# A change to a kernel

A Trainium2 kernel in raw Bass. Each change is traced through the code before it is run; then its result is given, and at the end why.

## The inputs

From the reference program:

~~~python
kernel_name = 'mk_gps_d1_gnn_r8_5b1157'
~~~

The reference program's inputs, by name, type and shape:

~~~text
x: float32 [1250, 768]
src: int32 [40000]
dst: int32 [40000]
edge_type_3: int32 [40000]
L0_gnn_W1: float32 [3, 768, 768]
L0_gnn_q1: float32 [768, 4]
L0_gnn_k1: float32 [768, 4]
L0_gnn_b1: float32 [768]
L0_gnn_W2: float32 [3, 768, 768]
L0_gnn_q2: float32 [768, 1]
L0_gnn_k2: float32 [768, 1]
L0_gnn_b2: float32 [768]
L0_mix_W_qkv: float32 [768, 2304]
L0_mix_b_qkv: float32 [2304]
L0_mix_W_out: float32 [768, 768]
L0_mix_b_out: float32 [768]
L0_ffn_weight_t: int8 [768, 768]
L0_ffn_bias: float32 [768]
~~~

## The kernel

This version passes the check below. Parts that the changes do not touch are left out, as marked.

~~~python
from contextlib import ExitStack
import concourse.bass as bass
from concourse import mybir
F32 = mybir.dt.float32
F16 = mybir.dt.float16
BF16 = mybir.dt.bfloat16
I32 = mybir.dt.int32
I8 = mybir.dt.int8
U16 = mybir.dt.uint16
ALU = mybir.AluOpType
ACT = mybir.ActivationFunctionType
AX = mybir.AxisListType
ds = bass.ds
P = 128
N = 1250
D = 768
E = 40000
R = 3
# ... lines 19 to 21 left out
NB = -(-N // P)
NPAD = NB * P
# ... lines 24 to 74 left out
def build(nc, x, src, dst, et, W1, q1, k1, b1, W2, q2, k2, b2, Wqkv, bqkv, Wo, bo, wf, bf, W1t, W2t, out):
    ctx = ExitStack()
    with ctx:
        def sem(name):
            return ctx.enter_context(nc.semaphore(name))
        base = 16512
        used = [base]
        def keep(name, shape, dt, size):
            n = size
            for s in shape[1:]:
                n *= s
            t = nc.alloc_sbuf_tensor_at(name, shape, dt, offset=used[0])
            used[0] += -(-n // 32) * 32
            return t
        def place(name, shape, dt, offset):
            return nc.alloc_sbuf_tensor_at(name, shape, dt, offset=base + KEEP + -(-offset // 32) * 32)
        ident = keep("ident", [P, P], F32, 4)
        ident16 = keep("ident16", [P, P], F16, 2)
        identb = keep("identb", [P, P], BF16, 2)
        pat = keep("pat", [P, QN], U16, 2)
        iota_l = keep("iota_l", [P, P], F16, 2)
        neg_w = keep("neg_w", [P, NWN], F32, 4)
        kcol = keep("kcol", [P, NB, 2 * R * H], F32, 4)
        kcol_leak = keep("kcol_leak", [P, NB, R * H], F32, 4)
        mkt = keep("mkt", [P, H, NW], F32, 4)
        stat = keep("stat", [P, 2, 2, 6], F32, 4)
        mv = keep("mv", [P, 2, 2], F32, 4)
        rstd = keep("rstd", [P, 2, 1], F32, 4)
        bq_col = keep("bq_col", [P, K6], F32, 4)
        cst = keep("cst", [P, 4 + K6], F32, 4)
        vare = keep("vare", [P, 2, 1], F32, 4)
        fmv = keep("fmv", [P, NDB, 2], F32, 4)
        frstd = keep("frstd", [P, NDB, 1], F32, 4)
        tick = keep("tick", [P, 2], F32, 4)
        ones = keep("ones", [P, P], F32, 4)
        tabrow = keep("tabrow", [1, NTAB], I32, 4)
        wqk_hi = keep("wqk_hi", [P, K6, 2 * R * H], F16, 2)
        wqk_lo = keep("wqk_lo", [P, K6, 2 * R * H], F16, 2)
        wqk2_hi = keep("wqk2_hi", [P, K6, 2 * R], F16, 2)
        wqk2_lo = keep("wqk2_lo", [P, K6, 2 * R], F16, 2)
        codeT = keep("codeT", [P, NTP], F32, 4)
        sloT = keep("sloT", [P, NTP], F32, 4)
        zrow = keep("zrow", [P, 8], F16, 2)
        bcol = keep("bcol", [P, K6], F32, 4)
        bres = keep("bres", [P, K6], F32, 4)
        bsplit = keep("bsplit", [P, 3, K6], BF16, 2)
        ocol = keep("ocol", [P, K6], F32, 4)
        o2col = keep("o2col", [P, K6], F32, 4)
        osplit = keep("osplit", [P, 3, K6], BF16, 2)
        bq1 = keep("bq1", [P, K6], F32, 4)
        nbq = keep("nbq", [P, K6], F32, 4)
        bone = keep("bone", [2 * 3, P], BF16, 2)
        assert used[0] <= base + KEEP, used
        xt_hi = place("xt_hi", [P, K6, NPAD], F16, 0)
        xt_lo = place("xt_lo", [P, K6, NPAD], F16, 15360)
        wst = [place(f"wst{j}", [P, K6, CW], F32, 30720 + 9216 * j) for j in range(2)]
        w_hi = [place(f"w_hi{j}", [P, K6, CW], F16, 49152 + 4608 * j) for j in range(2)]
        w_lo = [place(f"w_lo{j}", [P, K6, CW], F16, 58368 + 4608 * j) for j in range(2)]
        X = place("X", [P, NB, D], F32, 67584)
# ... lines 134 to 139 stand in the diff
        yt_hi = place("yt_hi", [P, K6, NPAD], F16, 159984)
        yt_lo = place("yt_lo", [P, K6, NPAD], F16, 159984 + 15360)
        q_m = [place(f"q_m{j}", [P, RG], F32, 70656 + 1280 * j) for j in range(NRG)]
        kvd = place("kvd", [P, K6, AW], F32, 134144)
# ... lines 144 to 236 left out
        ps = ctx.enter_context(nc.psum_tensor("ps", [P, 8, 512], F32))
# ... lines 238 to 255 left out
        def sub(t, i):
            v = t[:, ds(i, 1)]
# ... lines 258 to 260 left out
            return v.rearrange(f"p o {' '.join(names)} -> p (o {names[0]}) {' '.join(names[1:])}")
        consts_done = sem("consts_done")
        x_in = [sem(f"x_in{p}") for p in range(NB // 2)]
        bias_in = sem("bias_in")
        st_done = sem("st_done")
# ... lines 266 to 271 stand in the diff
        tl_done = sem("tl_done")
        w_in = [sem(f"w_in{j}") for j in range(2)]
        w_hi_done = sem("w_hi_done")
        w_lo_done = sem("w_lo_done")
        g_done = sem("g_done")
# ... lines 277 to 314 left out
        tab_io = sem("tab_io")
# ... lines 316 to 319 left out
        pat_done = sem("pat_done")
# ... lines 321 to 409 left out
        def store_window(sp, w, stage, u):
            sp.wait_ge(ct_ev, w + 2)
            sp.dma_start(ct_d[:, ds(w, 1), :].rearrange("p o n -> p (o n)"), stage[u][:, :]).then_inc(ct_out[u], 16)
# ... lines 413 to 483 left out
        def _(sp):
            for p in range(NB // 2 - 1):
                sp.dma_start(X[:, 2 * p:2 * p + 2, :], x[2 * p * P:(2 * p + 2) * P, :].rearrange("(b p) d -> p b d", p=P)).then_inc(x_in[p], 16)
            sp.dma_start(X[:, NB - 2, :], x[(NB - 2) * P:(NB - 1) * P, :]).then_inc(x_in[NB // 2 - 1], 16)
            sp.wait_ge(consts_done, 1)
            sp.dma_start(X[0:TAIL, NB - 1, :], x[(NB - 1) * P:N, :]).then_inc(x_in[NB // 2 - 1], 16)
# ... lines 490 to 504 left out
            sp.dma_start(tab_d.rearrange("o w -> w o"), tabi[:, :]).then_inc(tab_io, 16)
            sp.wait_ge(tab_io, 16)
            sp.dma_start(tabrow[:, :], tab_d[:, :]).then_inc(tab_io, 16)
# ... lines 508 to 662 left out
            def weights_piece2(m, k):
                sp.dma_start(wst[m % 2][:, ds(k, 1), :], CH2[m][:, ds(k, 1), :]).then_inc(w_in[m % 2], 16)
            for m in range(2 * R):
# ... lines 666 to 672 left out
                def block_pair(m, ii):
                    if M2_0 <= m < M2_0 + 3:
                        for jw in range(2):
                            w = 2 * (NB // 2 * (m - M2_0) + ii) + jw
                            sp.wait_ge(mk2_step, 2 * w + 1)
                            sp.dma_start(mb2[jw][0:WK, :], mb_d[ds(w, 1), :, :].rearrange("o p n -> (o p) n")).then_inc(mb_in[jw], 16)
# ... lines 679 to 683 left out
                    if m == M2_0 + 3:
                        for u in range(2):
                            b = 2 * ii + u
                            sp.dma_start(x2[0][:, ds(b, 1), 0:2 * D], x2_d[0, ds(b, 1), :, :].rearrange("b p n -> p b n")).then_inc(x2_in[0], 16)
# ... lines 688 to 729 left out
        def _(pool):
            pool.memset(X[:, NB - 1, :], 0.0).then_inc(consts_done, 1)
            pool.memset(ident[:, :], 0.0)
            pool.memset(ones[:, :], 1.0)
            pool.memset(cst[:, 0:1], 1e-5)
            pool.memset(cst[:, 1:2], -0.5)
            pool.memset(cst[:, 2:3], -MAGIC)
            pool.memset(cst[:, 4:4 + K6], 0.0)
            pool.memset(cst[:, 3:4], -BIG).then_inc(consts_done, 1)
            pool.wait_ge(consts_done, 2)
            pool.affine_select(out=ident[:, :], in_=ident[:, :], compare_op=ALU.not_equal, fill=1.0, base=0,
                               pattern=[[-1, P]], channel_multiplier=1).then_inc(consts_done, 1)
            pool.wait_ge(consts_done, 3)
            pool.tensor_copy(ident16[:, :], ident[:, :]).then_inc(consts_done, 1)
# ... lines 744 to 757 left out
            pool.affine_select(out=bone[:, :], in_=bone[:, :], compare_op=ALU.is_gt, fill=4992.0, base=-2, pattern=[[0, P]], channel_multiplier=1)
            pool.tensor_copy(identb[:, :], ident[:, :]).then_inc(consts_done, 1)
            def rstd_part(j, n, mean_var, out, rows=P):
                pool.wait_ge(mv_done, n + 1)
                pool.tensor_tensor(vare[0:rows, j, :], mean_var[0:rows, 1:2], cst[0:rows, 0:1], ALU.add).then_inc(vare_done, 1)
                pool.wait_ge(vare_done, n + 1)
# ... lines 764 to 770 stand in the diff
            pool.tensor_scalar(qkn[:, :, :, :], qkn[:, :, :, :], SPLIT, None, ALU.mult).then_inc(qk_ready, 1)
            pool.tensor_scalar(qkn2[:, :, :], qkn2[:, :, :], SPLIT, None, ALU.mult).then_inc(qk_ready, 1)
            pool.wait_ge(qk_ready, 66)
            pool.tensor_copy(qk_hi[:, :, :, :], qkn[:, :, :, :]).then_inc(qk_ready, 1)
            pool.tensor_copy(qk2_hi[:, :, :], qkn2[:, :, :]).then_inc(qk_ready, 1)
            pool.wait_ge(qk_ready, 68)
            pool.tensor_tensor(qk_lo[:, :, :, :], qkn[:, :, :, :], qk_hi[:, :, :, :], ALU.subtract).then_inc(qk_ready, 1)
            pool.tensor_tensor(qk2_lo[:, :, :], qkn2[:, :, :], qk2_hi[:, :, :], ALU.subtract).then_inc(qk_ready, 1)
# ... lines 779 to 781 left out
            pool.tensor_tensor(nbq[:, :], cst[:, 4:4 + K6], bq_col[:, :], ALU.subtract).then_inc(bq_done, 1)
# ... lines 783 to 786 left out
            pool.tensor_tensor(o2col[:, :], ocol[:, :], osplit[:, 0, :], ALU.subtract).then_inc(ob_step, 1)
# ... lines 788 to 790 left out
            pool.tensor_tensor(ocol[:, :], o2col[:, :], osplit[:, 1, :], ALU.subtract).then_inc(ob_step, 1)
# ... lines 792 to 795 left out
            pool.tensor_tensor(bres[:, :], bcol[:, :], bsplit[:, 0, :], ALU.subtract).then_inc(bf_step, 1)
# ... lines 797 to 799 left out
            pool.tensor_tensor(bcol[:, :], bres[:, :], bsplit[:, 1, :], ALU.subtract).then_inc(bf_step, 1)
# ... lines 801 to 823 left out
            pool.memset(xt_hi[:, :, ND:NPAD], 0.0)
# ... lines 825 to 830 left out
            def p_low(g, r, ss):
                for j in range(2):
# ... lines 833 to 835 left out
                    pool.tensor_tensor(pl2[j][:, 0:GW], p2[j][:, :], ph2[j][:, 0:GW], ALU.subtract).then_inc(plo_done, 1)
# ... lines 837 to 840 left out
            for g in range(NG):
                for r in range(R):
                    if g < NG - 1 or r == 0:
                        with pool.Fori(1 if g == 0 and r == 0 else 0, NB // 2) as ss:
                            p_low(g, r, ss)
                    else:
                        for ss in range(NB // 2):
                            p_low(g, r, ss)
                            for b in stats_of(r, ss):
                                rstd_part(b % 2, NB + b, fmv[:, b, :], frstd[:, b, :], DB)
            for b in range(NDB - 2, NDB):
                rstd_part(b % 2, NB + b, fmv[:, b, :], frstd[:, b, :], DB)
        @block.scalar
        def _(act):
            def w_hi_part(c):
                act.wait_ge(w_in[c % 2], 16 * loads_to(c))
# ... lines 857 to 871 stand in the diff
            def window_out(w, bank, stage, u, stored):
                act.wait_ge(ct_cnt, w + 1)
                act.wait_ge(ct_out[u], 16 * stored + 16)
                act.activation(stage[u][:, :].rearrange("p (q n) -> p q n", q=2), ps[:, bank:bank + 2, 0:QH], ACT.Copy).then_inc(ct_ev, 1)
            for c in range(2):
                with act.Fori(0, NB // 2) as ii:
                    for j in range(2):
# ... lines 879 to 881 left out
                        act.activation(ev_m[j][:, :], ev_t[j][:, :], ACT.Relu, scale=-1.0).then_inc(kv_m, 1)
                        act.wait_ge(kv_m, n + 1)
                        act.activation(ev_m[j][:, :], ev_m[j][:, :], ACT.Exp, scale=-1.0).then_inc(kv_e, 1)
                        if c == 1:
                            window_out(W_K + 2 * ii + j, 2 * j, cb, j, ii)
                w_hi_part(c + 2)
            for c in range(2):
                with act.Fori(0, NB // 2) as ii:
# ... lines 890 to 892 left out
                w_hi_part(c + 4)
# ... lines 894 to 898 left out
            def wt_high(t):
# ... lines 900 to 902 left out
                act.activation(wt_hi[t % 3][:, :], wt[t % 6][:, :], ACT.Copy, scale=SPLIT).then_inc(wt_hi_done, 1)
            act.wait_ge(bq_done, 1)
            for c in range(2):
                for fb in range(3):
# ... lines 907 to 912 left out
                    for g in range(NRG):
# ... lines 914 to 917 left out
                        act.activation(q_m[g][:, :], ps[:, g, 0:RG], ACT.Relu, bias=nbq[:, q:q + 1], scale=-1.0).then_inc(q_mm, 1)
                        act.wait_ge(q_mm, n + 1)
                        act.activation(q_m[g][:, :], q_m[g][:, :], ACT.Exp, scale=-1.0).then_inc(q_ee, 1)
                    late_out(wa + QW - 1)
                w_hi_part(C_O + c)
            for i in range(NB):
                for hf in range(2):
                    act.wait_ge(y_tr, 2 * i + hf + 1)
                    act.activation(yt_hi[:, 3 * hf:3 * hf + 3, i * P:(i + 1) * P], ps[:, 2 + hf, 0:3 * P].rearrange("p (k n) -> p k n", k=3),
                                   ACT.Copy).then_inc(y_hi, 1)
                for w in block_windows(i):
                    late_out(w)
                if i == 2:
                    act.wait_ge(wt_used, WT_TILES)
                    act.activation(wqk_hi[:, :, :], ps[:, 4, 0:K6 * 2 * R * H].rearrange("p (k n) -> p k n", k=K6), ACT.Copy, scale=SPLIT ** -2).then_inc(wqk_step, 1)
                    act.activation(wqk2_hi[:, :, :], ps[:, 5, 0:K6 * 2 * R].rearrange("p (k n) -> p k n", k=K6), ACT.Copy, scale=SPLIT ** -2).then_inc(wqk_step, 1)
            for g, (b0, b1) in enumerate(ROWS):
                act.wait_ge(kr_done, g + 1)
                act.activation(kq[:, b0 * P:b1 * P], ps[0:2 * R * H, g, 0:(b1 - b0) * P], ACT.Copy).then_inc(kr_out, 1)
            act.wait_ge(kc_free, 1)
            act.activation(kcol_leak[:, :, :], kcol[:, :, R * H:2 * R * H], ACT.Copy, scale=0.2).then_inc(kl_done, 1)
            act.sem_inc(ev_out[0], 16)
            act.sem_inc(ev_out[1], 16)
            def node_values(n):
# ... lines 942 to 944 left out
                act.activation(kbc[0:WK, h, :].rearrange("p (q n) -> p q n", q=3), ps[0:WK, b:b + 3, 0:ND // 3], ACT.Copy).then_inc(kb_done, 1)
            node_values(0)
            node_values(1)
            def xr_part(n):
                if n % NB == 0 and n == 2 * NB:
                    act.wait_ge(g_free, 6 * NB + 2)
                if n >= 2 * NB:
                    act.wait_ge(ev_out[n % 2], 16 * ((n - 2 * NB) // 2) + 16)
                    act.wait_ge(g_done, 4 * NB + n + 1)
                    act.activation(ev[n % 2][:, :], ps[:, 6 + n % 2, 0:CW], ACT.Copy).then_inc(g_free, 1)
                if n % NB == NB - 1 and n // NB + 2 < 2 * R + 2:
                    w_hi_part(C_O + n // NB + 2)
            def mask(w):
# ... lines 958 to 964 left out
                act.activation(mt[w % 2][:, :, :].rearrange("p a (u k) -> p u a k", u=2),
                               CT[:, 2 * w:2 * w + 2, :, :, :].rearrange("p u a r d -> p u a (r d)"),
                               ACT.Relu, bias=cst[:, 3:4], scale=BIG).then_inc(mt_done, 1)
            def mask_out(w):
# ... lines 969 to 973 left out
                act.activation(mb[w % 2][0:WK, :], psb[0:WK, o:o + ND], ACT.Copy).then_inc(mb_done, 1)
# ... lines 975 to 986 left out
            for n in range(S1 // PM, NE):
# ... lines 988 to 992 left out
                if 0 <= j < 2:
                    act.activation(tb[j][:, :], qbc[0][:, 1, :], ACT.Exp, bias=kcol_leak[:, j, 0:1]).then_inc(y_exp, 1)
                elif 2 <= j < 4:
                    act.activation(vb_f[j - 2][:, :], qbc[0][:, 0, :], ACT.Exp, bias=kcol[:, j - 2, R * H:R * H + 1]).then_inc(x_done, 1)
            def head_tail(h, step):
                b0, b1 = PARTS[step // 3]
                if step % 3 == 0:
# ... lines 1000 to 1002 left out
                    act.activation(he_e[0:DB, b0:b1, :], he_m[0:DB, b0:b1, :], ACT.Relu, scale=-1.0).then_inc(hx_step, 1)
                elif step % 3 == 1:
                    act.wait_ge(hx_step, 6 * h + step)
                    act.activation(he_e[0:DB, b0:b1, :], he_e[0:DB, b0:b1, :], ACT.Exp, scale=-1.0).then_inc(hx_step, 1)
                else:
                    act.activation(he[0:DB, b0:b1, 0:HD], he_m[0:DB, b0:b1, :], ACT.Relu).then_inc(hx_step, 1)
            def head_sums(h):
# ... lines 1010 to 1012 left out
                for b0, b1 in PARTS:
                    bank = bank_of(h, b0)
                    act.activation(he[0:DB, b0:b1, :].rearrange("p (a b) n -> p a (b n)", b=2), ps[0:DB, bank:bank + (b1 - b0) // 2, 0:2 * (HD + 1)],
                                   ACT.Copy).then_inc(he_done, 1)
            def pair(i, ss, sums_of=None):
                a, n = i % R * H + i // R, i * NB + 2 * ss
                for j in range(2):
                    act.wait_ge(v_step, n + j + 1)
                    act.activation(tb[j][:, :], qbc[i % 2][:, 1, :], ACT.Exp, bias=sub(kcol_leak, 2 * ss + j)[:, a:a + 1]).then_inc(y_exp, 1)
                if sums_of is not None:
                    head_sums(sums_of)
                for j in range(2):
                    act.wait_ge(p_done, n + j + 1)
                    act.activation(vb[j][:, :], qbc[i % 2][:, 0, :], ACT.Exp, bias=sub(kcol, 2 * ss + j)[:, R * H + a:R * H + a + 1]).then_inc(x_done, 1)
# ... lines 1027 to 1044 left out
            def ht_hi(hf, k0, k1):
                for k in range(k0, k1):
                    b, n = BLOCKS[k], hf * NDB + k
                    act.wait_ge(tr_done, 2 * NB + n + 1)
                    act.activation(xt_hi[:, 3 * hf:3 * hf + 3, b * DB:(b + 1) * DB],
                                   ps[:, n % 4, 0:3 * DB].rearrange("p (k n) -> p k n", k=3), ACT.Copy).then_inc(th_done, 1)
# ... lines 1051 to 1056 left out
            for g, (b0, b1) in enumerate(ROWS):
                act.wait_ge(kr_done, len(ROWS) + g + 1)
                act.activation(kq2[:, b0 * P:b1 * P], ps[0:2 * R, g, 0:(b1 - b0) * P], ACT.Copy).then_inc(kr_out, 1)
            act.wait_ge(kc_free, 2)
            act.activation(kcol_leak[:, :, 0:R], kcol[:, :, R:2 * R], ACT.Copy, scale=0.2).then_inc(kl_done, 1)
            w_hi_part(C_2 + 1)
            def x2_hi(m, ii):
                for j in range(2):
# ... lines 1065 to 1067 left out
                    act.activation(ev2[j][:, 1, :], ps[:, 6 + j, 0:CW], ACT.Copy).then_inc(xr_hi, 1)
# ... lines 1069 to 1073 left out
            def p_hi(g, r, ss):
                n = U2 + (g * R + r) * NB + 2 * ss
                for j in range(2):
                    act.wait_ge(p_done, n + j + 3)
                    act.wait_ge(mm_done, n + j + 1)
                    act.activation(ph2[j][:, 0:GW], p2[j][:, :], ACT.Copy).then_inc(phi_done, 1)
            for m in range(2 * R):
                c = C_2 + m + 1
                if 1 <= m < 2 * R - 1:
                    with act.Fori(0, 3) as ii:
# ... lines 1084 to 1086 left out
                        act.activation(w_hi[c % 2][:, ds(2 * ii, 2), :], wst[c % 2][:, ds(2 * ii, 2), :], ACT.Copy).then_inc(w_hi_done, 1)
# ... lines 1088 to 1099 left out
            def transposed(b):
# ... lines 1101 to 1103 left out
                act.activation(fqt[b % 2][:, :, 0:DB], ps16[:, b % 2 if b >= 2 else 6 + b, 0:K6 * DB].rearrange("p (k n) -> p k n", k=K6), ACT.Copy).then_inc(f_cp, 1)
            def quantised(b):
                act.wait_ge(f_step, 3 * b + 3)
                act.activation(fq[b][0:DB, :], fn[b % 2][0:DB, :], ACT.Identity, bias=cst[0:DB, 2:3]).then_inc(fq_done, 1)
            for g in range(NG):
                for r in range(R):
# ... lines 1110 to 1112 left out
                    else:
                        for ss in range(NB // 2):
                            exponentials2(g, r, ss)
                            if 1 <= ss <= 3:
                                act.wait_ge(wf_in, 16)
                                k2 = slice(2 * ss - 2, 2 * ss)
                                act.activation(wf16[:, k2, :], wf8[:, k2, :].bitcast(I8), ACT.Copy).then_inc(wf_done, 1)
# ... lines 1120 to 1130 left out
        def _(dve):
            dve.sem_inc(tl_done, 4)
# ... lines 1133 to 1136 left out
            def tables(k):
                if k == 0:
# ... lines 1139 to 1143 left out
                    dve.scalar_tensor_tensor(e_key[0:rest, 2, :], e_flt[0:rest, 2, 1, :], 3.0, e_flt[0:rest, 2, 2, :], ALU.mult, ALU.add).then_inc(e_step, 1)
# ... lines 1145 to 1155 left out
                elif k == 1:
# ... lines 1157 to 1168 left out
                    for rows, c in edges:
                        dve.tensor_tensor(e_code[0:rows, c, :], e_blk[0:rows, c, :], e_key[0:rows, c, :], ALU.add)
                        last = dve.scalar_tensor_tensor(e_lo[0:rows, c, :], e_blk[0:rows, c, :], -float(P) / A_STEP, e_flt[0:rows, c, 0, :], ALU.mult, ALU.add)
                    last.then_inc(blk_done, 1)
                    dve.wait_ge(consts_done, 5)
                    dve.tensor_copy(pat[:, :], patf[:, :]).then_inc(pat_done, 1)
# ... lines 1175 to 1180 left out
                elif k == 3:
# ... lines 1182 to 1185 left out
                    dve.scalar_tensor_tensor(ovl[:, :], srow[:, 1, :], wlo[:, 0:1], wrk[:, :], ALU.is_ge, ALU.mult).then_inc(e_row, 1)
                    dve.wait_ge(e_row, 3)
                    dve.scalar_tensor_tensor(srow[:, 0, :], ovl[:, :], -1000.0, tix[:, 1, :], ALU.mult, ALU.add)
                    dve.tensor_tensor(srow[:, 1, :], ovl[:, :], tix[:, 0, :], ALU.mult).then_inc(e_row, 1)
                    dve.wait_ge(e_row, 4)
                    dve.tensor_reduce(tab[:, 3:4], srow[:, 0, :], AX.X, ALU.min)
                    dve.tensor_reduce(tab[:, 4:5], srow[:, 1, :], AX.X, ALU.max).then_inc(e_row, 1)
                elif k == 4:
# ... lines 1194 to 1196 left out
                    dve.tensor_tensor(tab[:, 5:6], tab[:, 4:5], tab[:, 0:1], ALU.subtract).then_inc(e_base, 1)
# ... lines 1198 to 1200 left out
                    dve.tensor_scalar(tab[:, 7:8], tab[:, 6:7], 1.0 / TM, MAGIC, ALU.mult, ALU.add).then_inc(e_base, 1)
                    dve.wait_ge(e_base, 4)
                    dve.tensor_scalar(tab[:, 1:2], tab[:, 7:8], MAGIC, None, ALU.subtract).then_inc(e_row, 1)
                    dve.wait_ge(e_tr, 2)
                    dve.wait_ge(e_row, 6)
                    dve.scalar_tensor_tensor(tab[:, 6:7], tab[:, 1:2], 512.0, tab[:, 0:1], ALU.mult, ALU.add)
# ... lines 1207 to 1209 left out
            def row_stats(src, j, n, mean_var, rows=P):
                for hf in range(2):
                    dve.bn_stats(stat[0:rows, j, hf, :], src[0:rows, hf * CW:(hf + 1) * CW]).then_inc(st_done, 1)
                dve.wait_ge(st_done, 2 * n + 2)
                dve.memset(tick[:, j:j + 1], 0.0)
                dve.bn_aggr(mean_var[0:rows, :], stat[0:rows, j, :, :].rearrange("p a b -> p (a b)")).then_inc(mv_done, 1)
# ... lines 1216 to 1222 stand in the diff
                    for hf in range(2):
                        lo_half(2 * p + j, j, hf)
            for p in range(NB // 2):
                dve.wait_ge(x_in[p], 16 if p < NB // 2 - 1 else 32)
                for j in range(2):
# ... lines 1228 to 1238 stand in the diff
                dve.tensor_scalar(oh_q[0:ET, u, :], pat[0:ET, :], codes[:, k:k + 1], neg_w[0:ET, ds(w, 1)], ALU.subtract, ALU.is_equal)
                return dve.tensor_scalar(oh_p[0:ET, u, :], iota_l[0:ET, :], slots[:, k:k + 1], None, ALU.is_equal)
            def one_hots(w, tile0, count, first):
                tf = nc.s_assert_within(tile0, 0, NT - 1, skip_runtime_bounds_check_because="the table holds first tiles of 0 to NT - 1")
                codes, slots = codeT[0:ET, ds(tf, TF)], sloT[0:ET, ds(tf, TF)]
# ... lines 1244 to 1248 left out
                with dve.Fori(0, count) as jj:
                    n1 = dve.snap(first + jj + 1)
                    t0 = dve.snap(nc.s_assert_within(tf + TM * jj + TF, TF, NTP - TM, skip_runtime_bounds_check_because="tile0 + TF + TM * count <= NTP for every window of the table"))
                    more, more_slots = codeT[0:ET, ds(t0, TM)], sloT[0:ET, ds(t0, TM)]
# ... lines 1253 to 1256 left out
            def w_lo_part(c):
# ... lines 1258 to 1261 left out
                dve.tensor_tensor(w_lo[c % 2][:, :, :], wst[c % 2][:, :, :], w_hi[c % 2][:, :, :], ALU.subtract).then_inc(w_lo_done, 1)
            def count_part(w):
                one_hots(w, *window(dve, w))
            def k_sum(c, n, j):
                dve.wait_ge(g_done, n + 1)
                dve.wait_ge(kv_out, n + 1)
                dve.tensor_tensor(ev_t[j][:, :], ps[:, 6 + j, 0:CW], bk_bc[:, c * CW:(c + 1) * CW], ALU.add).then_inc(g_free, 1)
            def k_part(c, n, j, k_block):
# ... lines 1270 to 1275 stand in the diff
                for j in range(2):
                    k_sum(0, 2 * p + j, j)
                if p < 3:
                    tables(2 + p)
                for j in range(2):
# ... lines 1281 to 1289 stand in the diff
                        of_w = window(dve, W_K + 2 * ii + j + 1)
                        k_sum(1, NB + 2 * ii + j, j)
                        one_hots(W_K + 2 * ii + j + 1, *of_w)
                    for j in range(2):
                        k_part(1, NB + 2 * ii + j, j, sub(KF, 2 * ii + j))
                if i0 == 0:
                    w_lo_part(2)
            for c in range(2):
                for i0, i1 in ((0, 1), (1, NB // 2)):
                    with dve.Fori(i0, i1) as ii:
# ... lines 1300 to 1307 left out
                    if i0 == 0:
                        w_lo_part(3 + c)
            count_part(W_S + 1)
            count_part(W_S + 2)
# ... lines 1312 to 1321 left out
            def wt_low(t, k):
                dve.wait_ge(wt_hi_done, t + 1)
                dve.scalar_tensor_tensor(wt_lo[k % 3][:, :], wt[k][:, :], SPLIT, wt_hi[k % 3][:, :], ALU.mult, ALU.subtract).then_inc(wt_lo_done, 1)
            def query_block(q):
                wa = W_Q + QW * q
                for k in range(K6):
                    wt_low(6 * q + k, k)
                    if k in (1, 3, 4)[:QW - 1]:
                        count_part(wa + (1, 3, 4).index(k) + 1)
# ... lines 1331 to 1335 left out
                count_part(wa + QW)
# ... lines 1337 to 1362 left out
            for i in range(NB):
                if i + 1 < NB:
                    normalised(i + 1)
                for hf in range(2):
                    dve.wait_ge(y_hi, 2 * i + hf + 1)
                    dve.tensor_tensor(yt_lo[:, 3 * hf:3 * hf + 3, i * P:(i + 1) * P], ps[:, 2 + hf, 0:3 * P].rearrange("p (k n) -> p k n", k=3),
                                      yt_hi[:, 3 * hf:3 * hf + 3, i * P:(i + 1) * P], ALU.subtract).then_inc(y_lo, 1)
# ... lines 1370 to 1372 left out
                if i == 3:
                    dve.wait_ge(wqk_step, 2)
                    dve.scalar_tensor_tensor(wqk_lo[:, :, :], ps[:, 4, 0:K6 * 2 * R * H].rearrange("p (k n) -> p k n", k=K6), SPLIT ** -2, wqk_hi[:, :, :],
                                             ALU.mult, ALU.subtract).then_inc(wqk_step, 1)
                    dve.scalar_tensor_tensor(wqk2_lo[:, :, :], ps[:, 5, 0:K6 * 2 * R].rearrange("p (k n) -> p k n", k=K6), SPLIT ** -2, wqk2_hi[:, :, :],
                                             ALU.mult, ALU.subtract).then_inc(wqk_step, 1)
# ... lines 1379 to 1390 left out
            for w in range(NW):
# ... lines 1392 to 1394 left out
                for k, h in enumerate(range(H - 1, -1, -1)):
# ... lines 1396 to 1403 left out
                    dve.tensor_tensor_reduce(out=tt_junk[k][0:WK, :], in0=kbc[0:WK, h, :], in1=mb[w % 2][0:WK, :], scale=1.0, scalar=2 * BIG,
                                             op0=ALU.subtract, op1=ALU.max, accum_out=mkt[0:WK, h, w:w + 1]).then_inc(mk_step, 1)
                if w in LO_AT:
                    w_lo_part(C_X + LO_AT.index(w))
            def softmax_tables(t0, nh, tr_count, q_sem, q_count, mr, qr, al, al2, mx, mx2, tq):
# ... lines 1409 to 1419 left out
                dve.scalar_tensor_tensor(al2[0:NW, :, :, :].rearrange("p a b c -> p (a b c)"), flat, 0.2, flat, ALU.mult, ALU.max).then_inc(t_step, 1)
# ... lines 1421 to 1425 left out
                dve.scalar_tensor_tensor(mx[0:NW, :, :], mx2[0:NW, :, :], 1e-2 * BIG, mx2[0:NW, :, :], ALU.is_gt, ALU.mult).then_inc(t_step, 1)
                dve.wait_ge(t_step, t0 + 8)
                tv = tq[0:NW, :, :, :].rearrange("p s (r h) d -> p s r h d", r=R)
                for r in range(R):
                    dve.tensor_tensor(tv[:, 0, r, :, :], qv[:, r, :, :], mx[0:NW, :, :], ALU.subtract).then_inc(t_step, 1)
                    dve.scalar_tensor_tensor(tv[:, 1, r, :, :], qv[:, r, :, :], 0.2, mx[0:NW, :, :], ALU.mult, ALU.subtract).then_inc(t_step, 1)
# ... lines 1432 to 1470 left out
            def weights_pair(i, ss, vb=vb):
# ... lines 1472 to 1477 left out
                for j in range(2):
                    dve.wait_ge(v_step, n + j + 3)
                    dve.wait_ge(mm_done, n + j + 1)
                    dve.scalar_tensor_tensor(pf[j][:, 0:ND].rearrange("p (w d) -> p w d", d=WN), vb[j][:, :].rearrange("p (w d) -> p w d", d=WN), 2.0,
                                             CT[:, :, ds(2 * ss + j, 1), r, :].rearrange("p w o d -> p w (o d)"),
                                             ALU.min, ALU.mult).then_inc(p_done, 1)
# ... lines 1484 to 1501 left out
            def ht_lo(hf, k0, k1):
                for k in range(k0, k1):
                    b, n = BLOCKS[k], hf * NDB + k
                    dve.wait_ge(th_done, 2 * NB + n + 1)
                    dve.tensor_tensor(xt_lo[:, 3 * hf:3 * hf + 3, b * DB:(b + 1) * DB],
                                      ps[:, n % 4, 0:3 * DB].rearrange("p (k n) -> p k n", k=3),
                                      xt_hi[:, 3 * hf:3 * hf + 3, b * DB:(b + 1) * DB], ALU.subtract).then_inc(tl_done, 1)
# ... lines 1509 to 1517 left out
            def x2_lo(m, ii):
                for j in range(2):
                    dve.wait_ge(xr_hi, m * NB + 2 * ii + j + 1)
                    dve.tensor_tensor(ev2[j][:, 0, :], ps[:, 6 + j, 0:CW], ev2[j][:, 1, :], ALU.subtract).then_inc(g_free, 1)
            def maxima2(m, ii):
                for jw in range(2):
# ... lines 1524 to 1527 left out
                    dve.tensor_tensor_reduce(out=tt_junk2[jw][0:WK, :], in0=kbc2[0:WK, :], in1=mb2[jw][0:WK, :], scale=1.0, scalar=2 * BIG,
                                             op0=ALU.subtract, op1=ALU.max, accum_out=mk2[jw][0:WK, :]).then_inc(mk2_step, 1)
                    dve.wait_ge(mk2_step, 2 * w + 5)
                    dve.tensor_copy(mkt[0:WK, 0, ds(w, 1)], mk2[jw][0:WK, :]).then_inc(mk2_step, 1)
            def low_piece(c, k):
                dve.wait_ge(w_hi_done, parts_to(c - 1) + k + 1)
                weights_free(dve, c - 2)
                dve.tensor_tensor(w_lo[c % 2][:, ds(2 * k, 2), :], wst[c % 2][:, ds(2 * k, 2), :], w_hi[c % 2][:, ds(2 * k, 2), :],
                                  ALU.subtract).then_inc(w_lo_done, 1)
# ... lines 1537 to 1545 left out
            def p_count(g, r, ss):
                n = U2 + (g * R + r) * NB + 2 * ss
                for j in range(2):
                    dve.wait_ge(x_done, n + j + 1)
                    dve.wait_ge(plo_done, n - U2 + j + 1)
                    dve.scalar_tensor_tensor(p2[j][:, :].rearrange("p (w d) -> p w d", d=WN), v2[j][:, :].rearrange("p (w d) -> p w d", d=WN), 2.0,
                                             CT[:, g * GN:(g + 1) * GN, ds(2 * ss + j, 1), r, :].rearrange("p w o d -> p w (o d)"),
                                             ALU.min, ALU.mult).then_inc(p_done, 1)
# ... lines 1554 to 1572 left out
            def group_out(g):
                dve.wait_ge(mm_done, H * R * NB + (g + 1) * R * NB + 2)
                for b in range(2):
# ... lines 1576 to 1585 left out
                    for hf in range(2):
                        dve.scalar_tensor_tensor(y[0:DB, hf * CW:(hf + 1) * CW], ps[0:DB, bank + hf, 0:CW], oz[b][0:DB, 1:2],
                                                 ac[b][0:DB, hf * CW:(hf + 1) * CW], ALU.mult, ALU.add).then_inc(o_step, 1)
# ... lines 1589 to 1591 left out
            def quantise(b):
                j = b % 2
                dve.wait_ge(rstd_done, NB + b + 1)
                if b >= 2:
                    dve.wait_ge(fq_done, b - 1)
                dve.tensor_scalar(fn[j][0:DB, :], fx[0:DB, b, :], fmv[0:DB, b, 0:1], frstd[0:DB, b, :], ALU.subtract, ALU.mult).then_inc(f_step, 1)
                dve.wait_ge(f_step, 3 * b + 1)
                dve.tensor_scalar(fn[j][0:DB, :], fn[j][0:DB, :], 50.0, MAGIC, ALU.mult, ALU.add).then_inc(f_step, 1)
                dve.wait_ge(f_step, 3 * b + 2)
                dve.tensor_scalar(fn[j][0:DB, :], fn[j][0:DB, :], MAGIC + 127.0, MAGIC - 128.0, ALU.min, ALU.max).then_inc(f_step, 1)
            for g in range(NG):
                dve.wait_ge(q2b_in[g % 2], 16 * (g // 2 + 1))
                for r in range(R):
                    if g < NG - 1 or r == 0:
                        with dve.Fori(1 if g == 0 and r == 0 else 0, NB // 2) as ss:
                            weights_part(g, r, ss)
                    else:
                        for ss in range(NB // 2):
                            weights_part(g, r, ss)
                            for b in stats_of(r, ss):
                                if b % 4 == 0:
                                    dve.wait_ge(fx_in[b // 4], 16)
                                row_stats(fx[:, b, :], b % 2, NB + b, fmv[:, b, :], DB)
# ... lines 1615 to 1623 left out
            for b in range(NDB - 2, NDB):
                row_stats(fx[:, b, :], b % 2, NB + b, fmv[:, b, :], DB)
            def block_out(b):
                dve.wait_ge(f_mm, b + 1)
                for hf in range(2):
                    cols = slice(hf * CW, (hf + 1) * CW)
                    dve.scalar_tensor_tensor(fx[0:DB, b, cols], ps[0:DB, 4 + 2 * (b % 2) + hf, 0:CW], 0.02 * 0.01, fx[0:DB, b, cols],
                                             ALU.mult, ALU.add).then_inc(f_out, 1)
# ... lines 1632 to 1636 left out
        def _(pe):
            pe.wait_ge(consts_done, 4)
            def table_rows():
                pe.wait_ge(e_step, 4)
                pe.wait_ge(blk_done, 4)
                for c, rows in enumerate((P, P, NT - 2 * P)):
                    o = slice(c * P, c * P + rows)
                    pe.transpose(ps[0:ET, 0, o], e_code[0:rows, c, :], ident[0:rows, 0:rows])
                    pe.transpose(ps[0:ET, 1, o], e_lo[0:rows, c, :], ident[0:rows, 0:rows])
                    for m in range(2):
                        last = pe.transpose(ps[0:NTAB, 2 + m, o], tbc[0:rows, c, m, :], ident[0:rows, 0:rows])
                last.then_inc(e_tr, 1)
            def table_sums():
# ... lines 1650 to 1663 stand in the diff
                for k in range(K6):
                    a_hi, a_lo = t_hi[:, k, ds(i * P, P)], t_lo[:, k, ds(i * P, P)]
                    pe.matmul(ps[:, bank, 0:CW], a_hi, hi[:, k, :], start=(k == 0), stop=False)
                    pe.matmul(ps[:, bank, 0:CW], a_hi, lo[:, k, :], start=False, stop=False)
                    last = pe.matmul(ps[:, bank, 0:CW], a_lo, hi[:, k, :], start=False, stop=(k == K6 - 1))
                return last
            pe.wait_ge(tl_done, 2 * NB + 4)
            def count_window(w, bank, count, first):
# ... lines 1672 to 1682 left out
                with pe.Fori(0, count) as jj:
# ... lines 1684 to 1690 left out
            for i in range(NB):
                pe.wait_ge(g_free, i + 1)
                product(0, xt_hi, xt_lo, i, 6 + i % 2).then_inc(g_done, 1)
# ... lines 1694 to 1697 left out
            pe.wait_ge(tab_io, 32)
            for c in range(1, 4):
                pe.wait_ge(w_lo_done, c + 1)
                with pe.Fori(0, NB // 2) as ii:
                    for j in range(2):
# ... lines 1703 to 1706 left out
                        product(c, xt_hi, xt_lo, 2 * ii + j, 6 + j).then_inc(g_done, 1)
# ... lines 1708 to 1893 left out
            for hf in range(2):
                pe.wait_ge(hn_in[hf], 16)
                for i, b in enumerate(BLOCKS):
# ... lines 1897 to 1899 left out
                    pe.wait_ge(tl_done, 2 * NB + n + 1)
                    for k in range(3):
                        last = pe.transpose(ps[:, n % 4, k * DB:(k + 1) * DB], hn[hf][0:DB, b, k * P:(k + 1) * P], ident[0:DB, 0:DB])
                    last.then_inc(tr_done, 1)
            pe.wait_ge(tl_done, 4 * NB + 4)
# ... lines 1905 to 1907 left out
            for m in range(2 * R):
                cc = C_2 + m
                pe.wait_ge(w_lo_done, parts_to(cc))
                with pe.Fori(0, NB // 2) as ii:
                    for j in range(2):
                        pe.wait_ge(g_free, 12 * NB + m * NB + 2 * ii + j + 1)
                        product(cc, xt_hi, xt_lo, 2 * ii + j, 6 + j).then_inc(g_done, 1)
                if m == 2 * R - 2:
                    pe.wait_ge(mk2_step, 2 * NW + 4)
                    pe.wait_ge(kr_out, 2 * len(ROWS))
                    pe.transpose(ps[0:NW, 0, 0:WK], mkt[0:WK, 0, :], ident[0:WK, 0:WK]).then_inc(t_tr, 1)
# ... lines 1919 to 2014 left out
~~~

## The check

Each version is built for the chip and then run in the instruction-level simulator with its race detector on. The run must end, and the outputs must be finite and agree with the reference within bounds. A version can fail by a data race, a semaphore race, a deadlock, NaN or inf, wrong values, a read of memory that it has not written, or a refusal by the build. The simulator fills memory that was never written with NaN and refuses most reads of bytes that still belong to an earlier tile. The race detector takes semaphore waits and drains, with what follows from them, as order. Queue order serves between TensorE's matmuls and transposes, except in the row-tile case below; on another engine it does not order a compute instruction's write after an earlier compute instruction's read, whatever the distance. It also counts as data races, when nothing orders them, two engines on one PSUM bank and 32-partition quadrant, reads included; two matmuls from different row tiles of one tiling mode into one bank and quadrant; and two Pool instructions in which different Q7 cores both read or both write the same 16 partitions, the cores being counted from each operand's start partition. A wait on an engine's compute instruction covers its earlier compute instructions. Most reads of SBUF or PSUM bytes last written under another tensor's name are refused, padding included.

## Change 1, to the kernel above

~~~diff
--- before.py
+++ after.py
@@ -134,6 +134,7 @@
         KF = place("KF", [P, NB, D], F32, 98304)
         V = place("V", [P, NB, K6, P + 1], F32, 129024)
         QF = place("QF", [P, K6, NPAD], F32, 98304)
+        nmr = place("nmr", [P, 2, 1], F32, 172800)
         xn = [place(f"xn{j}", [P, D], F32, 159984 + 3072 * j) for j in range(2)]
         ev_t = [place(f"ev_t{j}", [P, CW], F32, 166400 + 1536 * j) for j in range(2)]
         ev_m = [place(f"ev_m{j}", [P, CW], F32, 169600 + 1536 * j) for j in range(2)]
@@ -266,6 +267,7 @@
         mv_done = sem("mv_done")
         vare_done = sem("vare_done")
         rstd_done = sem("rstd_done")
+        nmr_done = sem("nmr_done")
         ln_done = sem("ln_done")
         tr_done = sem("tr_done")
         th_done = sem("th_done")
@@ -764,7 +766,10 @@
                 pool.tensor_tensor(out[0:rows, :], vare[0:rows, j, :], cst[0:rows, 1:2], ALU.pow).then_inc(rstd_done, 1)
             with pool.Fori(0, NB // 2) as ii:
                 for j in range(2):
-                    rstd_part(j, 2 * ii + j, mv[:, j, :], rstd[:, j, :])
+                    n = 2 * ii + j
+                    rstd_part(j, n, mv[:, j, :], rstd[:, j, :])
+                    pool.wait_ge(rstd_done, n + 1)
+                    pool.tensor_scalar(nmr[:, j, :], mv[:, j, 0:1], -1.0, rstd[:, j, :], ALU.mult, ALU.mult).then_inc(nmr_done, 1)
             pool.wait_ge(e_row, 7)
             pool.memset(V[:, :, :, P:P + 1].rearrange("p b k o -> p (b k) o"), 1.0).then_inc(consts_done, 1)
             pool.wait_ge(qk_ready, 64)
@@ -857,15 +862,18 @@
                 if c >= 2:
                     weights_free(act, c - 2)
                 act.activation(w_hi[c % 2][:, :, :], wst[c % 2][:, :, :], ACT.Copy).then_inc(w_hi_done, 1)
-            for i0, i1, c in ((0, NB // 2 - 1, 0), (NB // 2 - 1, NB // 2, 1)):
-                with act.Fori(i0, i1) as ii:
-                    for j in range(2):
-                        for hf in range(2):
-                            n = 2 * (2 * ii + j) + hf
-                            act.wait_ge(tr_done, n + 1)
-                            act.activation(xt_hi[:, 3 * hf:3 * hf + 3, ds((2 * ii + j) * P, P)],
-                                           ps[:, 2 * j + hf, 0:3 * P].rearrange("p (k n) -> p k n", k=3), ACT.Copy).then_inc(th_done, 1)
-                w_hi_part(c)
+            for p in range(NB // 2):
+                for j in range(2):
+                    act.wait_ge(nmr_done, 2 * p + j + 1)
+                    act.activation(xn[j][:, :], X[:, 2 * p + j, :], ACT.Identity, bias=nmr[:, j, :], scale=rstd[:, j, :]).then_inc(ln_done, 1)
+                for j in range(2):
+                    for hf in range(2):
+                        i = 2 * p + j
+                        act.wait_ge(tr_done, 2 * i + hf + 1)
+                        act.activation(xt_hi[:, 3 * hf:3 * hf + 3, i * P:(i + 1) * P],
+                                       ps[:, 4 * (p % 2) + 2 * j + hf, 0:3 * P].rearrange("p (k n) -> p k n", k=3), ACT.Copy).then_inc(th_done, 1)
+                if p >= NB // 2 - 2:
+                    w_hi_part(p - (NB // 2 - 2))
             act.sem_inc(ct_ev, 1)
             act.sem_inc(ct_out[0], 16)
             act.sem_inc(ct_out[1], 16)
@@ -1216,7 +1224,7 @@
             def lo_half(i, j, hf):
                 dve.wait_ge(th_done, 2 * i + hf + 1)
                 dve.tensor_tensor(xt_lo[:, 3 * hf:3 * hf + 3, ds(i * P, P)],
-                                  ps[:, 2 * j + hf, 0:3 * P].rearrange("p (k n) -> p k n", k=3),
+                                  ps[:, 4 * (i // 2 % 2) + 2 * j + hf, 0:3 * P].rearrange("p (k n) -> p k n", k=3),
                                   xt_hi[:, 3 * hf:3 * hf + 3, ds(i * P, P)], ALU.subtract).then_inc(tl_done, 1)
             def pair_low(p):
                 for j in range(2):
@@ -1228,11 +1236,6 @@
                     row_stats(X[:, 2 * p + j, :], j, 2 * p + j, mv[:, j, :])
                 if p >= 1:
                     pair_low(p - 1)
-                for j in range(2):
-                    dve.wait_ge(rstd_done, 2 * p + j + 1)
-                    dve.tensor_scalar(xn[j][:, :], X[:, 2 * p + j, :], mv[:, j, 0:1], rstd[:, j, :], ALU.subtract, ALU.mult).then_inc(ln_done, 1)
-            tables(0)
-            pair_low(NB // 2 - 1)
             for i in range(3):
                 dve.sem_inc(oh_free[i], 1)
             def one_hot(u, codes, slots, k, w):
@@ -1270,6 +1273,8 @@
                 dve.wait_ge(kv_e, n + 1)
                 dve.scalar_tensor_tensor(k_block[:, c * CW:(c + 1) * CW], ev_t[j][:, :], 0.0, ev_m[j][:, :], ALU.max, ALU.add).then_inc(kv_out, 1)
             w_lo_part(0)
+            pair_low(NB // 2 - 1)
+            tables(0)
             tables(1)
             dve.wait_ge(bias_in, 32)
             for p in range(NB // 2):
@@ -1281,9 +1286,10 @@
                     k_part(0, 2 * p + j, j, KF[:, 2 * p + j, :])
                 if p == 2:
                     w_lo_part(1)
-            dve.wait_ge(tab_io, 32)
-            dve.wait_ge(pat_done, 1)
-            count_part(0)
+                if p == 3:
+                    dve.wait_ge(tab_io, 32)
+                    dve.wait_ge(pat_done, 1)
+                    count_part(0)
             for i0, i1 in ((0, 1), (1, NB // 2)):
                 with dve.Fori(i0, i1) as ii:
                     for j in range(2):
@@ -1650,14 +1656,15 @@
                 pe.wait_ge(e_row, 6)
                 pe.wait_ge(e_const, 1)
                 pe.matmul(ps[0:NTAB, 0, 0:1], ltri[:, :], tab[:, 1:2], start=True, stop=True).then_inc(e_tr, 1)
-            with pe.Fori(0, NB // 2) as ii:
+            for p in range(NB // 2):
                 for j in range(2):
-                    i = 2 * ii + j
+                    i = 2 * p + j
                     pe.wait_ge(ln_done, i + 1)
                     for hf in range(2):
-                        pe.wait_ge(tl_done, 2 * i + hf + 1)
+                        if p >= 2:
+                            pe.wait_ge(tl_done, 2 * i + hf + 1 - 4)
                         for k in range(3):
-                            last = pe.transpose(ps[:, 2 * j + hf, k * P:(k + 1) * P], xn[j][:, (3 * hf + k) * P:(3 * hf + k + 1) * P], ident[:, :])
+                            last = pe.transpose(ps[:, 4 * (p % 2) + 2 * j + hf, k * P:(k + 1) * P], xn[j][:, (3 * hf + k) * P:(3 * hf + k + 1) * P], ident[:, :])
                         last.then_inc(tr_done, 1)
             def product(c, t_hi, t_lo, i, bank):
                 hi, lo = w_hi[c % 2], w_lo[c % 2]
~~~

### Trace

1. Hunks in order.
   - `nmr` is a new SBUF tensor, [P,2,1] F32, 8 bytes at relative offset 172800.
   - `nmr_done` is a new semaphore.
   - Pool adds, per n = 2*ii+j, a wait on `rstd_done` and a `tensor_scalar` that writes `nmr[:, j, :]`.
   - ACT's loop is unrolled over p. It now writes `xn[j]` from `X`, increments `ln_done`, evacuates banks 4*(p%2)+2j+hf, and runs `w_hi_part(0)` and `w_hi_part(1)` after p=3 and p=4.
   - `lo_half` reads the new banks.
   - DVE loses its `rstd_done` waits and its `xn` writes. `tables(0)` and `pair_low(4)` leave this place.
   - `pair_low(4)` and `tables(0)` come after `w_lo_part(0)`.
   - `count_part(0)` and its two waits move inside p == 3.
   - PE's transposes are unrolled onto eight banks, and the `tl_done` wait is shifted by 4 and skipped for p < 2.

2. Placement of `nmr`. `ev_m1` starts at 169600+1536 = 171136 and ends at 172672, so 172800 is clear of it. `xn1` ends near 166144 after rounding. `yt_hi` covers 159984 to 175344 and does cover `nmr`, but it belongs to a later phase. `nmr` is written by Pool before ACT reads it, through `act.wait_ge(nmr_done, 2 * p + j + 1)`. Tensors in the omitted lines cannot be placed here.

3. Operands of the new instructions. Pool's `tensor_scalar` takes SBUF operands, an immediate and a [P,1] scalar. ACT's `Identity` takes [P,1] scale and bias, which the Trainium skill allows as per-partition pointer operands. The formula is x*rstd + (-mean*rstd), which equals the old normalisation. Values are right if ordering holds.

4. PSUM banks. Does PE overwrite a bank before its readers finish?
   - For p=0 banks 0–3 are used and for p=1 banks 4–7, each for the first time in this loop.
   - At p=2, i=4, hf=0 the wait is `tl_done` >= 2*4+0+1-4 = 5. The initial `dve.sem_inc(tl_done, 4)` plus the first lo half gives 5, and that half read bank 0.
   - At p=4, i=9, hf=1 the wait is 18+1+1-4 = 16, which is lo half 12, that is i=5, hf=1 in bank 3. PE writes bank 0+2+1 = 3.
   - The counts match exactly. `lo_half` itself waited on `th_done`, so ACT's read is covered too.
   - Products on banks 6 and 7 start after `pe.wait_ge(tl_done, 2 * NB + 4)`, so all 20 halves are over.

5. `xn[j]` reuse. ACT writes `xn[j]` for p=1 after its own p=0 waits on `tr_done` 1 to 4. Those are PE completions after reading both `xn` buffers. PE reads new data after `ln_done` i+1. Both directions are ordered.

6. Deadlock. DVE at p=4 runs stats 8 and 9 and `pair_low(3)`, which needs `th_done` 16 from ACT's p=3. ACT gets it from PE p=3, whose largest wait is `tl_done` 14+1+1-4 = 12, reached after `pair_low(1)`. `w_lo_part(0)` then needs `w_hi_part(0)`, which comes right after ACT's p=3. ACT's p=4 needs `nmr_done` 10 and `tr_done` 20, and PE p=4's largest `tl_done` wait is 16. No cycle appears. The consumer of `count_part(0)` lies partly in omitted lines. By p == 3 the sums 0 to 7 are issued, and no printed wait closes a loop.

7. Waits removed with the DVE block. The old iteration p was stats(p), `pair_low(p-1)`, then `dve.wait_ge(rstd_done, 2 * p + j + 1)` with the `tensor_scalar`. That wait also held back stats(p+1), and so protected `mv[:, j]`, which Pool reads in `rstd_part`. Is there still something that holds `bn_aggr` back?
   - DVE at p=0: wait `x_in[0]`, stats n=0 writes `mv[:, 0]`, stats n=1 writes `mv[:, 1]`. There is no `pair_low`.
   - DVE at p=1: wait `x_in[1]`, then stats n=2. Its only inner wait is `st_done` >= 6, DVE's own semaphore. Then `bn_aggr` writes `mv[:, 0]` again.
   - Pool at n=0 reads `mv[:, 0, 1:2]` for `vare`, and after `rstd_done` >= 1 reads `mv[:, 0, 0:1]` for `nmr`. Nothing on DVE waits for `vare_done`, `rstd_done` or `nmr_done` before n=2.
   - `x_in[1]` is incremented by a DMA that SP issued without any Pool dependency.
   - In a middle trip, p=3, DVE has passed `pair_low(1)` at p=2, which through `th_done`, `tr_done`, `ln_done` and `nmr_done` covers Pool only up to n=3. Stats n=6 overwrites `mv[:, 0]` that Pool reads for n=4. The chain is one pair too short.
   So the write to `mv` is unordered against Pool's reads.

8. The same question for `rstd` and `nmr`, now read by ACT. Pool at n=2 waits for `mv_done` >= 3, `vare_done` >= 3 and `rstd_done` >= 3, then writes `rstd[:, 0, :]` and `nmr[:, 0, :]`. ACT's read of both for n=0 signals `ln_done`, on which Pool never waits. Formerly `mv_done` 3 came from DVE after its own read of `rstd`, so that wait covered the read. Now the reader is on ACT, and `mv_done` 3 does not depend on it. This is a second unordered pair, with two buffers of only two slots. ACT's 768-element activation starts as soon as `nmr_done` 1 arrives, so overlap depends on DMA timing.

9. `stat[:, j]` reuse. For n=2, the `st_done` wait of n=1 falls on `bn_stats` instructions issued after n=0's `bn_aggr`, and a wait on a compute instruction covers earlier compute instructions of that engine. For n=3 the wait of n=2 does the same. This one remains ordered.

10. Weighing. Banks, `xn`, operand legality and the semaphore counts hold. The lost order is on `mv` (DVE write against Pool reads) and on `rstd` and `nmr` (Pool write against ACT reads), present from the second pair on. The race detector needs only a missing order, so this should be reported ahead of any wrong value that bad timing could produce. The forecast is a data race, first met on `mv`, `rstd` or `nmr` around n=2.

Verdict before the run: it fails with a data race (chance of passing: 4 in 100).

### Result

The version failed with a data race.

~~~text
RaceCondition: Single-core race (core 0)
WRITE(mv_59) without proper synchronization with prior op READ(mv_59) which is Pool instruction #29, but this WRITE is only synchronized with Pool instructions through #4.
Prior Instruction I-1474 :  PL TensorTensor wait:S[mv_done]>=R[Pool_tmp_1471] out=[dt.float32@vare_63_set:[[2, 128], [1, 1]]] in=[dt.float32@mv_59_set+1:[[4, 128], [1, 1]], dt.float32@cst_62_set:[[10, 128], [1, 1]]] op=AluOpType.add  update:S[vare_done]++1
Current Instruction I-4704 : DVE BNStatsAggregate out=[dt.float32@mv_59_set:[[4, 128], [1, 2]]] in=[dt.float32@stat_58_set:[[24, 128], [1, 12]]]  update:S[mv_done]++1
~~~

## Trying a fix

Step 7 found it: DVE's `bn_aggr` writes `mv` while Pool instruction #29, the `vare` add, may still read it; DVE is synchronized with Pool only through #4. Step 8's `rstd` and `nmr` share the slip. One `ln_done` wait before the stats supplies both orders, because ACT signals after Pool.

~~~diff
--- before.py
+++ after.py
@@ -1234,4 +1234,6 @@
                 dve.wait_ge(x_in[p], 16 if p < NB // 2 - 1 else 32)
                 for j in range(2):
+                    if p >= 1:
+                        dve.wait_ge(ln_done, 2 * p + j - 1)
                     row_stats(X[:, 2 * p + j, :], j, 2 * p + j, mv[:, j, :])
                 if p >= 1:
~~~

For block n, `ln_done` >= n-1 means that ACT finished block n-2, after Pool's `nmr_done` n-1. So `bn_aggr` follows Pool's reads of `mv`, and Pool, through `mv_done` n+1, writes `rstd` and `nmr` after ACT's read. ACT's previous pair needs no later DVE work, so no cycle forms. The remaining risks are a left-out tensor overlapping `nmr`, and PE's left-out lines around the moved `count_part(0)`. A pass is likelier than not. Chance of passing: 77 in 100.

The patched version passed the check.

The pass confirms that no race is left on `mv`, `rstd` or `nmr`; the patched version was not run on a chip. The patch cures the fault. It gives up DVE's freedom to take statistics of block n before ACT has normalised block n-2, holding `bn_stats` as well as `bn_aggr`. Every hunk of the change stays. The forecast's two risks rested partly on left-out lines, and neither appeared. The later `row_stats` calls use a separate `fmv` slot per block.

## Why change 1 failed

The deciding rule is the check's: a write after another engine's read needs an order that follows from semaphore waits or drains, directly or through other engines. Before the change, the `rstd_done` waits in the removed DVE block held back the next pair's statistics, and DVE's own read of `rstd` came before the next `mv_done`. The Trainium skill's architecture page calls unsynced concurrent access to the same memory a real hazard. A chip could therefore be harmed: a late Pool would take block 2's variance for block 0 (not run).

The trace in hindsight. The forecast was right. Step 7 decided it: "Nothing on DVE waits for `vare_done`, `rstd_done` or `nmr_done` before n=2". Its later instance, n=6 against n=4, also recounts correctly.

One small slip is in step 2: "`yt_hi` covers 159984 to 175344". `place` rounds the offset up to 160000, so it ends at 175360; the conclusion stands. Step 8 puts Pool's wait for `rstd_done` >= 3 before both writes. It comes after the `rstd` write, which raises that count, and before the `nmr` write alone; the missing order is the same.

Step 8's second fault, Pool rewriting `rstd` and `nmr` under ACT's reads, is not in the message. The patched version orders it through the same `ln_done` wait, since Pool's wait for `mv_done` n+1 follows it.

The result settles step 10's "`mv`, `rstd` or `nmr`" as `mv` first. Steps 2 and 6 lean partly on left-out lines.

To carry over. When a computation moves from one engine to another, list the waits removed with it and check whether one also kept the old engine from rewriting a small ring of slots. Then check the ring's new reader against the next writer.
